# Decoder layer: self-attention, cross-attention, normalisation and two-group mixture of experts

A Trainium2 kernel in raw Bass, and a series of changes to it. Each change is traced through the code, then its result is given.

The first phase runs numbered double steps from `FROM` to `TO`; each engine unrolls its own queue, and `due(n, after, count)` says which batch a job serves at step n. The Tensor queue issues scores, projections, transposes and mixes. Most projection outputs rotate through three PSUM banks, in the order of the tuples `EVEN` and `ODD`, and `free_bank` waits until the earlier use of a bank has been moved out. Scalar takes exponentials and moves results, Vector masks, normalises, applies the norms and picks two experts per group, and Pool spreads keys, takes roots and scatters token rows to DRAM with indirect DMAs. Only semaphores that count finished instructions order the queues: `made` and `moved` count per batch, `maxed`, `exped`, `normed` and `turned` twice per step. A second phase then runs the experts on the scattered rows.

## The inputs

The reference program's inputs, by name, type and shape:

~~~text
x: float32 [128, 128, 256]
ctx_1024: float32 [128, 128, 256]
mask_BxSxS2_ik1: int32 [128, 128, 128]
L0_attn_w_q: float32 [16, 64, 256]
L0_attn_w_k: float32 [16, 64, 256]
L0_attn_w_v: float32 [16, 64, 256]
L0_attn_w_o: float32 [1024, 256]
L0_xattn_Wq: float32 [256, 256]
L0_xattn_bq: float32 [256]
L0_xattn_Wk: float32 [256, 256]
L0_xattn_bk: float32 [256]
L0_xattn_Wv: float32 [256, 256]
L0_xattn_bv: float32 [256]
L0_xattn_Wo: float32 [256, 256]
L0_xattn_bo: float32 [256]
L0_ffn_router_w0: float32 [256, 32]
L0_ffn_wg0: float32 [32, 256, 128]
L0_ffn_wu0: float32 [32, 256, 128]
L0_ffn_wd0: float32 [32, 128, 256]
L0_ffn_router_w1: float32 [256, 32]
L0_ffn_wg1: float32 [32, 256, 128]
L0_ffn_wu1: float32 [32, 256, 128]
L0_ffn_wd1: float32 [32, 128, 256]
~~~

## The kernel

This version passes the check below. Parts that the changes do not touch are left out, as marked.

~~~python
import math
from contextlib import ExitStack
import concourse.bass as bass
from concourse import mybir
F32 = mybir.dt.float32
F32R = mybir.dt.float32r
BF16 = mybir.dt.bfloat16
I32 = mybir.dt.int32
U32 = mybir.dt.uint32
ALU = mybir.AluOpType
ACT = mybir.ActivationFunctionType
AX = mybir.AxisListType
P = 128
D = 256
KC = D // P
H, DH = 16, 64
HD = H * DH
PAIRS = H // 2
XH = 16
XD = D // XH
XPC = P // XD
XHALF = XPC // 2
GH = 8
PH = GH // 2
E, TOPK, NGRP = 32, 2, 2
NE = E * NGRP
HID = 128
WCOL = KC * 2 * HID + D
HALF = E // 2
EPS = 1e-5
BIG = float(2.0 ** 100)
SLOTS = NGRP * TOPK
# ... lines 33 to 36 left out
    def live(self, lag):
        return not isinstance(self.u, int) or self.first <= self.item(lag) < self.last
# ... lines 39 to 50 left out
    def turn(self, lag):
        return self.u + (self.p - lag - self.base) // self.n
def at(number, n, first, last):
    return When(number // n, number % n, n, first, last)
def wait(eng, sem, value):
    if isinstance(value, int) and value <= 0:
        return
    eng.wait_ge(sem, value)
# ... lines 59 to 61 left out
    def done(self, instruction):
        self.n += 1
        assert self.n <= self.size
        instruction.then_inc(self.sem, 1)
    def need(self, n=None):
        self.eng.wait_ge(self.sem, self.base + (self.n if n is None else n))
def spread(ap, axis, n):
    a = ap.unsqueeze(axis)
    shape = list(a.shape)
    shape[axis] = n
    return a.broadcast_to(shape)
EVEN = ("qk0", "o2", "qk1", "x1t", "v1", "xq", "xv", "xy")
ODD = ("qk2", "x2t", "o1", "route", "qk3", "xk", "rank", "v0", "xy")
QK = ("qk0", "qk1", "qk2", "qk3")
AFTER = dict(qk0=-4, qk1=-4, qk2=-3, qk3=-3, v0=-1, v1=0, o1=3, xk=3, x1t=4, xq=4, xv=4, o2=8, x2t=9, route=9, rank=11)
CROSS = 5
JBANKS = 3
def due(n, after, count):
    b, odd = divmod(n - after, 2)
    return b if not odd and 0 <= b < count else None
def use_of(n, name):
    return n // 2 * len(EVEN + ODD) + ((len(EVEN) + ODD.index(name)) if n % 2 else EVEN.index(name))
def bank_of(n, name):
    return use_of(n, name) % JBANKS
def bank_before(n, name, nb):
    for use in range(use_of(n, name) - JBANKS, use_of(n, name) - 6 * len(EVEN + ODD), -JBANKS):
        pair, place = divmod(use, len(EVEN + ODD))
        then, prior = (2 * pair + 1, ODD[place - len(EVEN)]) if place >= len(EVEN) else (2 * pair, EVEN[place])
        if prior == "xy":
            if 0 <= then - 1 - CROSS < 2 * nb:
                return prior, then - CROSS
# ... lines 93 to 95 left out
def decoder_layer(nc, xT, x, cT, mask, wq, wk, wv, wo, xwq, xbq, xwk, xbk, xwv, xbv, xwo, xbo,
                  r0, g0, u0, d0, r1, g1, u1, d1, out):
    NB = x.shape[0]
    N = NB * P
    TILES = NB * TOPK + E
    NT = NGRP * TILES
    PACK = 4
    SPARE = 4
    ROW = D + 16
    CODE, OWNER = D, D + 1
    x2_d = nc.dram_tensor("x2_d", (N, D), F32).ap()
    xs_d = [nc.dram_tensor(f"xs{g}_d", (TILES * P, ROW), F32).ap() for g in range(NGRP)]
    y_d = nc.dram_tensor("y_d", (SPARE * P + N * SLOTS, D), F32).ap()
    y_of_token = y_d[SPARE * P:SPARE * P + N * SLOTS, :].rearrange("(t s) d -> t (s d)", s=SLOTS)
    acc_d = nc.dram_tensor("acc_d", (N, D), F32).ap()
    keep = ExitStack()
    with keep:
        def tile(stack, name, shape, dt=F32):
            return stack.enter_context(nc.sbuf_tensor(name, shape, dt))
        def sem(name):
            return keep.enter_context(nc.semaphore(name))
        banks = [keep.enter_context(nc.psum_tensor(f"bank{i}", [P, 512], F32)) for i in range(8)]
# ... lines 118 to 121 left out
        CHUNK = 8
        PLACES = 7 * CHUNK
        PIECES = 2 * KC + 1
        CHUNK_LOAD = 16 * PIECES
# ... lines 126 to 148 left out
        with ExitStack() as one:
# ... lines 150 to 211 left out
            SELF_BANKS, CROSS_BANKS, PV, JB = banks[0:2], banks[2:4], banks[4], banks[5:8]
            HALVES = (slice(0, P // 2), slice(P // 2, P))
# ... lines 214 to 241 left out
            W_IN = 12 * 16
            PLACED = 16 * SLOTS
            CLEAR = 16 * NGRP
            FIRST_CLEAR, LEAD = -1, 5
            FROM, TO = -4, 2 * NB + 13
# ... lines 247 to 258 left out
            HIGH_DONE = [(split_first, 1), (split_high, 1), (split_high, 2), (split_high, 3)]
            LOW_DONE = [(split_first, 2), (split_first, 3), (split_low, 1), (split_low, 2)]
# ... lines 261 to 263 left out
            def steps_of(double_step):
                for n in range(FROM, TO + 1):
                    double_step(n)
            def heads_of(m):
                return divmod(m, 2) if 0 <= m < 2 * NB else None
            def live(m):
                return 0 <= m < 2 * NB
            def job_of(n, name):
                return due(n, AFTER[name], NB)
            def key_slot(b):
                return (0, 1, 0, 2)[b % 4]
            PASSES = ((0, 0), (0, 1), (1, 0))
            def jb(n, name):
                return JB[bank_of(n, name)]
# ... lines 278 to 301 left out
            def split_pair(n):
                pair, rest = divmod(n + 5, 4)
                return pair if not rest and 1 <= pair < NB // 2 else None
            with nc.Block() as block:
                @block.sync
                def _(sp):
# ... lines 308 to 328 left out
                    def double_step(n):
                        pair = split_pair(n + 3)
                        if pair is not None:
                            sp.wait_ge(x_split, pair)
                            load_pair(pair)
                        b = due(n, 1, NB)
                        if b is not None:
                            wait(sp, made["xv"], b - 1)
                            sp.dma_start(cT_s[b % 2][:, :, :].rearrange("p k t -> p (k t)"),
                                         cT[bass.ds(b, 1), :, :].rearrange("o p n -> (o p) n")).then_inc(cT_in[b % 2], 16)
                        b = due(n, 2, NB)
                        if b is not None:
                            wait(sp, moved["o1"], b)
                            sp.dma_start(x_s[:, :], x[bass.ds(b, 1), :, :].rearrange("o p n -> (o p) n")).then_inc(x_in, 16)
                        b = due(n, 3, NB)
                        if b is not None:
                            wait(sp, xmask_ready, b)
                            sp.dma_start(mask_s[:, :], mask[bass.ds(b, 1), :, :].rearrange("o p n -> (o p) n")).then_inc(mask_in, 16)
                        b = due(n, 9, NB)
                        if b is not None:
                            sp.wait_ge(x2_ready, b + 1)
                            sp.dma_start(x2_d[bass.ds(b * P, P), :], x2[b % 2][:, :]).then_inc(x2_out[b % 2], 16)
                        if n % 2 == 0:
                            clear_blocks(n // 2)
                        if n == 2 * NB - 1:
                            sp.wait_ge(made["v1"], NB)
                            first_half(sp, 0)
                        if n == 2 * NB + 2:
                            sp.wait_ge(mixed, 2 * NB)
                            first_half(sp, 1)
# ... lines 359 to 373 left out
                def _(pool):
# ... lines 375 to 419 left out
                    def split_y(m):
# ... lines 421 to 423 left out
                        if g == 0:
                            wait(pool, made["o1"], b)
                        nc.gpsimd.tensor_copy(yT_p[0][:, c, :], yT[:, :, :]).then_inc(y_high, 1)
                        pool.wait_ge(y_high, m + 1)
                        nc.gpsimd.tensor_tensor(yT_p[1][:, c, :], yT[:, :, :], yT_p[0][:, c, :].bitcast(F32), ALU.subtract).then_inc(y_split, 1)
                    def spread_keys(b):
                        keys = xkD[:, b % 2, :, :, :]
                        pool.wait_ge(moved["xk"], b + 1)
                        for m in range(KC):
                            last = nc.gpsimd.tensor_tensor(keys[:, m, 1:XHALF, :], spread(keys[:, m, 0, :], 1, XHALF - 1),
# ... lines 434 to 436 left out
                        nc.gpsimd.tensor_tensor(keys[:, :, 0, :], keys[:, :, 0, :], spread(own_head[:, 0:1], 2, P).broadcast_to([P, KC, P]),
                                                ALU.mult).then_inc(xk_ready, 1)
                    def root(w, b):
                        pool.wait_ge(var_ready[w], b + 1)
                        nc.gpsimd.tensor_tensor(rs[:, w:w + 1], spread_v[:, w:w + 1], minus_half[:, :], ALU.pow).then_inc(rsqrt_ready[w], 1)
# ... lines 442 to 457 left out
                    def token_rows(b):
                        p = b % 2
                        wait(pool, placed[p], b // 2 * PLACED)
                        pool.wait_ge(x2_ready, b + 1)
                        nc.gpsimd.tensor_copy(xrow[p][:, :, 0:D], spread(x2[p][:, :], 1, SLOTS))
                        nc.gpsimd.tensor_scalar(xrow[p][:, :, CODE], code[:, :], float(b * P * SLOTS), None, ALU.add).then_inc(xrow_ready, 1)
                    def scatter(b, slots):
                        p = b % 2
                        if 0 in slots:
                            pool.wait_ge(xrow_ready, b + 1)
                            pool.wait_ge(place_ready, b + 1)
                            pool.wait_ge(owner_in, b + 1)
                            pool.wait_ge(cleared, CLEAR * clears_for(b))
                        for j in slots:
                            nc.gpsimd.indirect_dma_start(
                                xs_d[j // TOPK][:, :], bass.IndirectOffsetOnAxis(ap=place[p][:, j:j + 1].bitcast(U32), axis=0),
                                xrow[p][:, j, :], None).then_inc(placed[p], 16)
                    def double_step(n):
                        if live(n - 2):
                            split_y(n - 2)
                        b = due(n, 4, NB)
                        if b is not None:
                            spread_keys(b)
                        b = due(n, 14, NB)
                        if b is not None:
                            scatter(b, (2, 3))
                        b = due(n, 12, NB)
                        if b is not None:
                            open_blocks(b)
                        if split_pair(n) is not None:
                            x_low(split_pair(n))
                        b = due(n, 8, NB)
                        if b is not None:
                            root(1, b)
                        b = due(n, 3, NB)
                        if b is not None:
                            root(0, b)
                        b = due(n, 13, NB)
                        if b is not None:
                            scatter(b, (0, 1))
                        b = due(n, 4, NB)
                        if b is not None:
                            wait(pool, moved["o2"], b - 1)
                            pool.wait_ge(x1_ready, b + 1)
                            nc.gpsimd.tensor_tensor(x1b[b % 2][:, :], x1[b % 2][:, :], xbo_s[:, :], ALU.add).then_inc(x1b_ready, 1)
                        b = due(n, 10, NB)
                        if b is not None:
                            token_rows(b)
                    steps_of(double_step)
                    for p in (0, 1):
                        pool.wait_ge(placed[p], PLACED * (NB // 2))
                @block.tensor
                def _(pe):
                    def chunks(out_ap, lhs, rhs, n=KC):
                        for k in range(n):
                            last = nc.tensor.matmul(out_ap, lhs(k), rhs(k), start=(k == 0), stop=(k == n - 1))
                        return last
                    def split_chunks(out_ap, lhs, rhs, n):
                        todo = [(k, *hs) for k in range(n) for hs in PASSES]
                        for i, (k, a, b) in enumerate(todo):
                            last = nc.tensor.matmul(out_ap, lhs(a, k), rhs(b, k), start=(i == 0), stop=(i == len(todo) - 1))
                        return last
                    def free_bank(n, name):
                        prior = bank_before(n, name, NB)
                        if prior:
                            wait(pe, xyT_in if prior[0] == "xy" else moved[prior[0]], prior[1])
                    def job(n, name):
                        b = job_of(n, name)
                        if b is None:
# ... lines 527 to 558 left out
                        elif name in ("xq", "xk"):
                            if name == "xq":
                                pe.wait_ge(moved["x1t"], b + 1)
                                w, r = xwq_s, x1T
                            else:
                                pe.wait_ge(cT_in[p], (b // 2 + 1) * 16)
                                w, r = xwk_s, cT_s[p]
                            for m in range(KC):
                                last = chunks(o[:, m * P:(m + 1) * P], lambda k: w[:, k, m * P:(m + 1) * P], lambda k: r[:, k, :])
                        elif name == "route":
                            pe.wait_ge(moved["x2t"], b + 1)
                            last = chunks(o[:, 0:NE], lambda k: x2T[:, k, :], lambda k: router_s[:, k, :])
                        elif name == "rank":
                            pe.wait_ge(hot_ready, b + 1)
                            nc.tensor.matmul(o[:, 0:NE], before_b[:, :], hot_b[:, :, :].rearrange("p g e -> p (g e)"), start=True, stop=False)
                            nc.tensor.matmul(o[:, 0:NE], ones_b[:, :], picked[:, :], start=False, stop=True)
                            last = nc.tensor.matmul(o[:, NE:2 * NE], ones_b[:, :], picked[:, :], start=True, stop=True)
                        else:
                            last = chunks(o[:, 0:D], lambda k: cT_s[p][:, k, :], lambda k: xwv_s[:, k, :])
                        last.then_inc(made[name], 1)
                    def score(n):
                        b, g = heads_of(n)
                        if g == 0:
                            pe.wait_ge(moved["qk3"], b + 2 - b % 2)
                        if not live(n - 2):
                            wait(pe, maxed, 2 * n)
                            wait(pe, probT_in, 2 * (n - 1))
                        for pair in range(PH):
                            for side in (0, 1):
                                last = nc.tensor.matmul(SELF_BANKS[side][:, pair * P:(pair + 1) * P], qT[HALVES[side], b % 4, g * PH + pair, :],
                                                        kT[HALVES[side], key_slot(b), g * PH + pair, :], start=True, stop=True)
                        last.then_inc(scores, 1)
                    def cross_score(x):
                        b, c = heads_of(x)
                        if c == 0:
                            pe.wait_ge(moved["xq"], b + 1)
                            pe.wait_ge(xk_ready, b + 1)
                        if not live(x - 2):
                            wait(pe, xmaxed, 2 * x)
                            wait(pe, xprobT_in, 2 * (x - 1))
                        for side in (0, 1):
                            last = nc.tensor.matmul(CROSS_BANKS[side][:, :], xqT[b % 2][HALVES[side], c, :],
                                                    xkD[HALVES[side], b % 2, c, :, :].rearrange("p h k -> p (h k)"), start=True, stop=True)
                        last.then_inc(xscores, 1)
                    def turn(n, side):
                        if not live(n - 1):
                            return
                        pe.wait_ge(normed, 2 * (n - 1) + side + 1)
                        if live(n):
                            pe.wait_ge(maxed, 2 * n + side + 1)
                        else:
                            wait(pe, probT_in, 2 * (n - 2) + side + 1)
                        for i in range(PH):
                            last = nc.tensor.transpose(SELF_BANKS[side][:, i * P:(i + 1) * P], prob[:, (n - 1) % 2, side * PH + i, :], ident[:, :])
                        last.then_inc(turned, 1)
                    def cross_turn(n, side):
                        x = n - CROSS
                        if not live(x - 1):
                            return
                        pe.wait_ge(xnormed, 2 * (x - 1) + side + 1)
                        if live(x):
                            pe.wait_ge(xmaxed, 2 * x + side + 1)
                        else:
                            wait(pe, xprobT_in, 2 * (x - 2) + side + 1)
                        for i in range(PH):
                            last = nc.tensor.transpose(CROSS_BANKS[side][:, i * P:(i + 1) * P], xprob[:, (x - 1) % 2, side * PH + i, :], ident[:, :])
                        last.then_inc(xturned, 1)
                    def mix(n):
                        if not live(n - 1):
                            return
                        b, g = heads_of(n - 1)
                        pe.wait_ge(probT_in, 2 * n)
                        wait(pe, yT_in, n - 1)
                        if g == 0:
                            pe.wait_ge(moved["v1"], b + 1)
                        for pair in range(PH):
                            for side in (0, 1):
                                f = (g * GH + 2 * pair + side) * DH
                                last = nc.tensor.matmul(PV[HALVES[side], pair * P:(pair + 1) * P], v_s[b % 2][:, f:f + DH],
                                                        probT[:, side * PH + pair, :], start=True, stop=True)
                        last.then_inc(mixed, 1)
                    def cross_mix(n):
                        x = n - 1 - CROSS
                        if not live(x):
                            return
                        b, c = heads_of(x)
                        pe.wait_ge(xprobT_in, 2 * x + 2)
                        free_bank(n, "xy")
                        if c == 0:
                            pe.wait_ge(moved["xv"], b + 1)
                        for j in range(XHALF):
                            for side in (0, 1):
                                last = nc.tensor.matmul(jb(n, "xy")[HALVES[side], 0:P], xvD[b % 2][:, 2 * c + side, j * 4 * XD:(j + 1) * 4 * XD],
                                                        xprobT[:, side * PH + j, :], start=(j == 0), stop=(j == XHALF - 1))
                        last.then_inc(xmixed, 1)
                    def double_step(n):
                        if n == 0:
                            pe.wait_ge(weights_in, W_IN)
                            pe.wait_ge(consts, 26)
                        if live(n):
                            score(n)
                        if live(n - CROSS):
                            cross_score(n - CROSS)
                        if n % 2 == 0:
                            job(n, "qk0")
                            turn(n, 0)
                            job(n, "o2")
                            turn(n, 1)
                            job(n, "qk1")
                            cross_turn(n, 0)
                            job(n, "x1t")
                            cross_turn(n, 1)
                            job(n, "v1")
                            job(n, "xq")
                            job(n, "xv")
                        else:
                            job(n, "qk2")
                            turn(n, 0)
                            job(n, "x2t")
                            turn(n, 1)
                            job(n, "o1")
                            cross_turn(n, 0)
                            job(n, "route")
                            job(n, "qk3")
                            cross_turn(n, 1)
                            job(n, "xk")
                            job(n, "rank")
                            job(n, "v0")
                        mix(n)
                        cross_mix(n)
                    steps_of(double_step)
                @block.scalar
                def _(act):
                    for n in (1, 2, 3):
                        weight_high(nc.scalar.copy, act, n)
                    act.wait_ge(weights_in, W_IN)
                    act.wait_ge(consts, 26)
                    def four_exponentials(dst, src_bias, acc, side):
                        for h in range(side * PH, (side + 1) * PH):
# ... lines 698 to 700 left out
                    def exponentials(n, side):
                        if live(n):
                            act.wait_ge(maxed, 2 * n + side + 1)
                            four_exponentials(prob[:, n % 2, :, :], negmax[n % 2], total[n % 2], side).then_inc(exped, 1)
                    def cross_exponentials(n, side):
                        x = n - CROSS
                        if live(x):
                            act.wait_ge(xmaxed, 2 * x + side + 1)
                            four_exponentials(xprob[:, x % 2, :, :], xnegmax[x % 2], xtotal[x % 2], side).then_inc(xexped, 1)
                    def move_turned(n, side):
                        if live(n - 1):
                            act.wait_ge(turned, 2 * (n - 1) + side + 1)
                            nc.scalar.copy(four(probT, side), SELF_BANKS[side][:, :]).then_inc(probT_in, 1)
                    def move_cross_turned(n, side):
                        x = n - 1 - CROSS
                        if live(x):
                            act.wait_ge(xturned, 2 * x + side + 1)
                            nc.scalar.copy(four(xprobT, side), CROSS_BANKS[side][:, :]).then_inc(xprobT_in, 1)
                    def move_y(n):
                        y = n - 2
# ... lines 721 to 725 left out
                        if live(x):
                            act.wait_ge(xmixed, x + 1)
                            nc.scalar.copy(xyT[:, x % 2, :], jb(n - 1, "xy")[:, 0:P]).then_inc(xyT_in, 1)
                    def move_qk(n, name):
                        b = job_of(n, name)
# ... lines 731 to 733 left out
                        if is_key(b):
                            nc.scalar.copy(keys(b, name), products(n, name)).then_inc(moved[name], 1)
                        else:
                            nc.scalar.mul(queries(b, name), products(n, name), DH ** -0.5).then_inc(moved[name], 1)
                    def move_v(n, name):
                        b = job_of(n, name)
                        if b is not None:
                            f = 512 * int(name[1])
                            act.wait_ge(made[name], b + 1)
                            nc.scalar.copy(v_s[b % 2][:, f:f + 512], jb(n, name)[:, :]).then_inc(moved[name], 1)
                    def owners(n):
                        b = due(n, 10, NB)
# ... lines 746 to 750 left out
                    def soften(n):
                        b = due(n, AFTER["route"], NB)
                        if b is not None:
                            act.wait_ge(moved["route"], b + 1)
                            nc.scalar.activation(soft[:, :], below[:, :], ACT.Exp).then_inc(soft_ready, 1)
                    def move_xk(n):
# ... lines 757 to 759 left out
                        if b == 0:
                            act.wait_ge(*LOW_DONE[2])
                        act.wait_ge(made["xk"], b + 1)
                        for m in range(KC):
                            last = nc.scalar.activation(xkD[:, b % 2, m, 0, :], jb(n, "xk")[:, m * P:(m + 1) * P], ACT.Identity,
                                                        bias=xbk_s[:, m:m + 1])
                        last.then_inc(moved["xk"], 1)
                    def double_step(n):
                        move_y(n)
                        cross_exponentials(n - 1, 1)
                        exponentials(n, 0)
                        move_turned(n, 0)
                        move_qk(n, "qk2" if n % 2 else "qk0")
                        exponentials(n, 1)
                        move_turned(n, 1)
                        if n % 2 == 0:
                            move_qk(n, "qk1")
                            cross_exponentials(n, 0)
                            move_cross_turned(n, 0)
                            move_cross_turned(n, 1)
                            move_v(n, "v1")
                            owners(n)
                        else:
                            cross_exponentials(n, 0)
                            move_cross_turned(n, 0)
                            move_qk(n, "qk3")
                            move_cross_turned(n, 1)
                            soften(n)
                            move_xk(n)
                            move_v(n, "v0")
                    steps_of(double_step)
                @block.vector
                def _(dve):
                    def x_split_high(pair):
                        dve.wait_ge(xT_in, (pair + 1) * 32)
                        nc.vector.tensor_copy(xT_p[pair % 2][0][:, :, :, :], xT_s[:, :, :, :]).then_inc(x_high, 1)
# ... lines 796 to 807 left out
                    def masked(n):
                        if not live(n):
                            return
                        if n == 0:
                            dve.wait_ge(*LOW_DONE[3])
                        dve.wait_ge(scores, n + 1)
                        wait(dve, turned, 2 * (n - 1))
                        for side in (0, 1):
                            four_masked(prob[:, n % 2, :, :], SELF_BANKS[side], causal, negmax[n % 2], side).then_inc(maxed, 1)
                    def cross_masked(n):
                        x = n - CROSS
                        if not live(x):
                            return
                        b, c = heads_of(x)
                        if c == 0:
                            dve.wait_ge(xmask_ready, b + 1)
                        dve.wait_ge(xscores, x + 1)
                        wait(dve, xturned, 2 * (x - 1))
                        for side in (0, 1):
                            four_masked(xprob[:, x % 2, :, :], CROSS_BANKS[side], xmask[b % 2], xnegmax[x % 2], side).then_inc(xmaxed, 1)
                    def normalise(n, side):
                        if not live(n):
                            return
                        h, count = slice(side * PH, (side + 1) * PH), 2 * n + side + 1
                        dve.wait_ge(exped, count)
                        nc.vector.reciprocal(inv[:, h], total[n % 2][:, h]).then_inc(inv_ready, 1)
                        dve.wait_ge(inv_ready, count)
                        nc.vector.tensor_tensor(prob[:, n % 2, h, :], prob[:, n % 2, h, :], spread(inv[:, h], 2, P), ALU.mult).then_inc(normed, 1)
                    def cross_normalise(n, side):
                        x = n - CROSS
                        if not live(x):
                            return
                        h, count = slice(side * PH, (side + 1) * PH), 2 * x + side + 1
                        dve.wait_ge(xexped, count)
                        nc.vector.reciprocal(xinv[:, h], xtotal[x % 2][:, h]).then_inc(xinv_ready, 1)
                        dve.wait_ge(xinv_ready, count)
                        nc.vector.tensor_tensor(xprob[:, x % 2, h, :], xprob[:, x % 2, h, :], spread(xinv[:, h], 2, P), ALU.mult).then_inc(xnormed, 1)
                    def move_transposed(n, name):
                        b = job_of(n, name)
                        if b is not None:
                            dve.wait_ge(made[name], b + 1)
                            dst = x1T if name == "x1t" else x2T
                            nc.vector.tensor_copy(dst[:, :, :].rearrange("p k t -> p (k t)"), jb(n, name)[:, 0:D]).then_inc(moved[name], 1)
                    def residual(n, name, w, step, total_s, other, ready, count):
                        b = job_of(n, name)
                        steps = Steps(dve, step, 2, b)
                        dve.wait_ge(made[name], b + 1)
                        dve.wait_ge(ready, count)
                        nc.vector.tensor_tensor(total_s[:, :], jb(n, name)[:, 0:D], other[:, :], ALU.add).then_inc(moved[name], 1)
                        dve.wait_ge(moved[name], b + 1)
                        steps.done(nc.vector.bn_stats(stats[:, w, :], total_s[:, :]))
                        return steps
                    def variance(steps, w):
                        steps.need()
                        steps.done(nc.vector.bn_aggr(mv[:, w, :], stats[:, w, :]))
                        steps.need()
                        nc.vector.tensor_scalar(spread_v[:, w:w + 1], mv[:, w, 1:2], EPS, None, ALU.add).then_inc(var_ready[w], 1)
                    def rank_moves(n):
                        b = due(n, 11, NB)
                        if b is None:
                            return
                        dve.wait_ge(made["rank"], b + 1)
                        rank, count = (jb(n, "rank")[:, c:c + NE].rearrange("p (g e) -> p g e", g=NGRP) for c in (0, NE))
                        wait(dve, first_ready, b)
                        nc.vector.tensor_tensor(beyond[:, :, :], rank, blocks[:, :, :], ALU.is_ge)
                        nc.vector.tensor_tensor(rank_first[:, :, :], rank, first[:, :, :], ALU.add)
                        nc.vector.tensor_tensor(opens, count, blocks[:, :, :], ALU.is_gt).then_inc(moved["rank"], 1)
                        dve.wait_ge(moved["rank"], b + 1)
                        nc.vector.tensor_tensor_scan(*(a[:, :, :].rearrange("p g e -> p (g e)") for a in (free_block, same_group, opened)), 0.0,
                                                     ALU.mult, ALU.add).then_inc(filled, 1)
                    def place_tokens(n):
                        b = due(n, 12, NB)
                        if b is None:
                            return
                        p = b % 2
                        steps = Steps(dve, place_step, 2, b)
                        dve.wait_ge(rows_of_ready, b + 1)
                        steps.done(nc.vector.tensor_tensor(hot[p][:, :, :, :], hot[p][:, :, :, :],
                                                           spread(rows_of[:, :, :], 2, TOPK), ALU.mult))
                        steps.need(1)
                        steps.done(nc.vector.tensor_reduce(rank_b[:, :], hot[p][:, :, :, :].rearrange("p g k e -> p (g k) e"), AX.X, ALU.add))
                        steps.need(2)
                        nc.vector.tensor_scalar(place[p][:, :], rank_b[:, :], float(P), None, ALU.mult).then_inc(place_ready, 1)
                    def top_two(n):
                        b = job_of(n, "route")
                        if b is None:
                            return
                        steps = Steps(dve, route_step, 6, b)
                        dve.wait_ge(made["route"], b + 1)
                        lg = jb(n, "route")[:, 0:NE].rearrange("p (g e) -> p g e", g=NGRP)
                        for g in range(NGRP):
                            steps.done(nc.vector.max(top8[:, g, :], lg[:, g, :]))
                        steps.need()
                        for g in range(NGRP):
                            steps.done(nc.vector.max_index(top8i[:, g, :], top8[:, g, :], lg[:, g, :]))
                        steps.done(nc.vector.tensor_tensor(below[:, NE:NE + NGRP], top8[:, :, 1], top8[:, :, 0], ALU.subtract))
                        nc.vector.tensor_tensor(below[:, 0:NE].rearrange("p (g e) -> p g e", g=NGRP), lg,
                                                top8[:, :, 0:1].broadcast_to([P, NGRP, E]), ALU.subtract).then_inc(moved["route"], 1)
                        steps.need(4)
                        steps.done(nc.vector.tensor_copy(choice[b % 2][:, :, :], top8i[:, :, 0:TOPK]))
                    def weigh(n):
                        b = due(n, 10, NB)
                        if b is None:
                            return
                        steps = Steps(dve, weigh_step, 4, b)
                        w_batch = weight[:, bass.ds(b, 1), :].rearrange("p o (g k) -> p (o g) k", g=NGRP)
                        dve.wait_ge(route_step, b * 6 + 6)
                        steps.done(nc.vector.tensor_tensor(hot[b % 2][:, :, :, :].rearrange("p g k e -> p (g k) e"), spread(iota_e[:, :], 1, SLOTS),
                                                           spread(choice[b % 2][:, :, :].rearrange("p g k -> p (g k)"), 2, E), ALU.is_equal))
                        dve.wait_ge(soft_ready, b + 1)
                        steps.done(nc.vector.tensor_reduce(soft_sum[:, :], soft[:, 0:NE].rearrange("p (g e) -> p g e", g=NGRP), AX.X, ALU.add))
                        steps.need(1)
                        steps.done(nc.vector.tensor_tensor(hot_b[:, :, :], hot[b % 2][:, :, 0, :], hot[b % 2][:, :, 1, :], ALU.add))
                        steps.need(2)
                        steps.done(nc.vector.reciprocal(soft_inv[:, :], soft_sum[:, :]))
                        steps.need(3)
                        nc.vector.tensor_tensor(picked[:, :], picked[:, :], hot_b[:, :, :].rearrange("p g e -> p (g e)"), ALU.add).then_inc(hot_ready, 1)
                        steps.need(4)
                        nc.vector.tensor_scalar(w_batch[:, :, 0], soft_inv[:, :], 1.0 / NGRP, None, ALU.mult)
                        nc.vector.scalar_tensor_tensor(w_batch[:, :, 1], soft[:, NE:NE + NGRP], 1.0 / NGRP, soft_inv[:, :], ALU.mult, ALU.mult)
                    def even_step(n):
                        masked(n)
                        cross_masked(n)
                        cross_normalise(n - 1, 1)
                        b2 = job_of(n, "o2")
                        if b2 is not None:
                            steps2 = residual(n, "o2", 1, norm2_step, sum2, x1b[b2 % 2], x1b_ready, b2 + 1)
                        normalise(n, 0)
                        if b2 is not None:
                            variance(steps2, 1)
                        move_transposed(n, "x1t")
                        normalise(n, 1)
                        if b2 is not None:
                            dve.wait_ge(rsqrt_ready[1], b2 + 1)
                            wait(dve, x2_out[b2 % 2], b2 // 2 * 16)
                            wait(dve, xrow_ready, b2 - 1)
                            nc.vector.tensor_scalar(x2[b2 % 2][:, :], sum2[:, :], mv[:, 1, 0:1], rs[:, 1:2],
                                                    ALU.subtract, ALU.mult).then_inc(x2_ready, 1)
                        weigh(n)
                        cross_normalise(n, 0)
                        b = job_of(n, "xq")
                        if b is not None:
                            dve.wait_ge(made["xq"], b + 1)
                            for m in range(KC):
                                last = nc.vector.tensor_scalar(xqT[b % 2][:, m, :], jb(n, "xq")[:, m * P:(m + 1) * P], xbq_s[:, m:m + 1],
                                                               XD ** -0.5, ALU.add, ALU.mult)
                            last.then_inc(moved["xq"], 1)
                            dve.wait_ge(mask_in, (b + 1) * 16)
                            nc.vector.tensor_scalar(xmask[b % 2][:, :], mask_s[:, :], 0.0, -BIG, ALU.is_equal, ALU.mult).then_inc(xmask_ready, 1)
                            dve.wait_ge(made["xv"], b + 1)
                            nc.vector.tensor_tensor(
                                xvD[b % 2][:, :, :].rearrange("p h (j d) -> p h j d", j=XHALF)[:, :, :, 0:XD],
                                jb(n, "xv")[:, 0:D].rearrange("p (h j d) -> p h j d", h=2 * KC, j=XHALF),
                                xbv_s[:, :].rearrange("p (h j d) -> p h j d", h=2 * KC, j=XHALF), ALU.add).then_inc(moved["xv"], 1)
                    def odd_step(n):
                        masked(n)
                        cross_masked(n)
                        cross_normalise(n - 1, 1)
                        move_transposed(n, "x2t")
                        normalise(n, 0)
                        if split_pair(n) is not None:
                            wait(dve, made["v1"], 2 * split_pair(n) - 2)
                            x_split_high(split_pair(n))
                        normalise(n, 1)
                        b1 = job_of(n, "o1")
                        if b1 is not None:
                            steps1 = residual(n, "o1", 0, norm1_step, sum1, x_s, x_in, (b1 + 1) * 16)
                            variance(steps1, 0)
                        top_two(n)
                        if b1 is not None:
                            dve.wait_ge(rsqrt_ready[0], b1 + 1)
                            wait(dve, x1b_ready, b1 - 1)
                            nc.vector.tensor_scalar(x1[b1 % 2][:, :], sum1[:, :], mv[:, 0, 0:1], rs[:, 0:1],
                                                    ALU.subtract, ALU.mult).then_inc(x1_ready, 1)
                        place_tokens(n - 1)
                        rank_moves(n)
                        cross_normalise(n, 0)
                    def double_step(n):
                        odd_step(n) if n % 2 else even_step(n)
                    steps_of(double_step)
        with ExitStack() as two:
            def sb(name, shape, dt=F32):
                return tile(two, name, shape, dt)
            sb("moe_room", [P, PLACES, WCOL])
            assert nc.sbuf_base == moe_at + PLACES * WCOL * 4
            PLACE_BITS = PLACES.bit_length()
            assert PACK == 4 and PACK * PLACE_BITS <= 24
            NQ, NX, NTO, NR, NS = 4, 10, 8, 4, 8
            assert NTO == 2 * NQ
            FIRST, COMBINE, FINAL, STORE = E + 10, 4, 9, 16
            LAST_CHUNK = TILES + 11
            STEPS = NT + E
# ... lines 1000 to 1018 left out
            XB, GB, HB, YB = banks[0:2], banks[2:4], banks[4], banks[5:7]
# ... lines 1020 to 1029 left out
            LATER = {}
# ... lines 1031 to 1245 left out
_INS = ["xT", "x", "cT", "mask", "wq", "wk", "wv", "wo", "xwq", "xbq", "xwk", "xbk", "xwv", "xbv", "xwo", "xbo",
        "r0", "g0", "u0", "d0", "r1", "g1", "u1", "d1"]
def kernel(x, ctx_1024, mask_BxSxS2_ik1, L0_attn_w_q, L0_attn_w_k, L0_attn_w_v, L0_attn_w_o, L0_xattn_Wq, L0_xattn_bq,
# ... lines 1249 to 1275 left out
    aps = [nc.dram_tensor(n, arrays[n].shape, mybir.dt.from_np(arrays[n].dtype), kind="ExternalInput").ap() for n in _INS]
    out = nc.dram_tensor("out", tuple(x.shape), F32, kind="ExternalOutput").ap()
# ... lines 1278 to 1281 left out
~~~

## The check

Each version is built for the chip and then run in the instruction-level simulator with its race detector on. The run must end, and the outputs must be finite and agree with the reference within bounds. A version can fail by a data race (a PSUM bank conflict among them), a semaphore race, a deadlock, NaN or inf, wrong values, a read of memory that it has not written, or a refusal by the build. The simulator fills memory that was never written with NaN and refuses most reads of bytes that still belong to an earlier tile.

## Change 1, to the kernel above

~~~diff
--- before.py
+++ after.py
@@ -71,7 +71,7 @@
     shape[axis] = n
     return a.broadcast_to(shape)
 EVEN = ("qk0", "o2", "qk1", "x1t", "v1", "xq", "xv", "xy")
-ODD = ("qk2", "x2t", "o1", "route", "qk3", "xk", "rank", "v0", "xy")
+ODD = ("qk2", "x2t", "o1", "qk3", "route", "rank", "xk", "v0", "xy")
 QK = ("qk0", "qk1", "qk2", "qk3")
 AFTER = dict(qk0=-4, qk1=-4, qk2=-3, qk3=-3, v0=-1, v1=0, o1=3, xk=3, x1t=4, xq=4, xv=4, o2=8, x2t=9, route=9, rank=11)
 CROSS = 5
@@ -579,10 +579,10 @@
                     def score(n):
                         b, g = heads_of(n)
                         if g == 0:
-                            pe.wait_ge(moved["qk3"], b + 2 - b % 2)
-                        if not live(n - 2):
-                            wait(pe, maxed, 2 * n)
-                            wait(pe, probT_in, 2 * (n - 1))
+                            for name in QK:
+                                pe.wait_ge(moved[name], b + 2 - b % 2)
+                        wait(pe, maxed, 2 * n)
+                        wait(pe, probT_in, 2 * (n - 1))
                         for pair in range(PH):
                             for side in (0, 1):
                                 last = nc.tensor.matmul(SELF_BANKS[side][:, pair * P:(pair + 1) * P], qT[HALVES[side], b % 4, g * PH + pair, :],
@@ -593,9 +593,8 @@
                         if c == 0:
                             pe.wait_ge(moved["xq"], b + 1)
                             pe.wait_ge(xk_ready, b + 1)
-                        if not live(x - 2):
-                            wait(pe, xmaxed, 2 * x)
-                            wait(pe, xprobT_in, 2 * (x - 1))
+                        wait(pe, xmaxed, 2 * x)
+                        wait(pe, xprobT_in, 2 * (x - 1))
                         for side in (0, 1):
                             last = nc.tensor.matmul(CROSS_BANKS[side][:, :], xqT[b % 2][HALVES[side], c, :],
                                                     xkD[HALVES[side], b % 2, c, :, :].rearrange("p h k -> p (h k)"), start=True, stop=True)
@@ -630,6 +629,7 @@
                         pe.wait_ge(probT_in, 2 * n)
                         wait(pe, yT_in, n - 1)
                         if g == 0:
+                            pe.wait_ge(moved["v0"], b + 1)
                             pe.wait_ge(moved["v1"], b + 1)
                         for pair in range(PH):
                             for side in (0, 1):
@@ -671,18 +671,18 @@
                             job(n, "v1")
                             job(n, "xq")
                             job(n, "xv")
+                            job(n, "rank")
                         else:
                             job(n, "qk2")
                             turn(n, 0)
                             job(n, "x2t")
                             turn(n, 1)
+                            job(n, "qk3")
+                            cross_turn(n, 0)
                             job(n, "o1")
-                            cross_turn(n, 0)
+                            cross_turn(n, 1)
                             job(n, "route")
-                            job(n, "qk3")
-                            cross_turn(n, 1)
                             job(n, "xk")
-                            job(n, "rank")
                             job(n, "v0")
                         mix(n)
                         cross_mix(n)
@@ -963,11 +963,12 @@
                         masked(n)
                         cross_masked(n)
                         cross_normalise(n - 1, 1)
+                        normalise(n, 0)
                         move_transposed(n, "x2t")
-                        normalise(n, 0)
                         if split_pair(n) is not None:
                             wait(dve, made["v1"], 2 * split_pair(n) - 2)
                             x_split_high(split_pair(n))
+                        place_tokens(n - 1)
                         normalise(n, 1)
                         b1 = job_of(n, "o1")
                         if b1 is not None:
@@ -979,7 +980,6 @@
                             wait(dve, x1b_ready, b1 - 1)
                             nc.vector.tensor_scalar(x1[b1 % 2][:, :], sum1[:, :], mv[:, 0, 0:1], rs[:, 0:1],
                                                     ALU.subtract, ALU.mult).then_inc(x1_ready, 1)
-                        place_tokens(n - 1)
                         rank_moves(n)
                         cross_normalise(n, 0)
                     def double_step(n):
~~~

The ODD bank rotation, the Tensor queue's odd-step job order and the Vector queue's odd-step order change, job(n, "rank") moves to the even branch, and several Tensor waits are added or made unconditional. Two things are to be checked: whether job_of(n, "rank") yields every batch on the steps that call it, and whether each free_bank wait names a use that the Tensor queue issued earlier.

`AFTER["rank"]` is 11, and `due` returns None whenever n - 11 is odd. The edited Tensor queue calls `job(n, "rank")` only under `if n % 2 == 0`, so `job_of` gives None at every call. No rank matmul is issued, and `made["rank"]` stays at 0. On the Vector queue `rank_moves(11)` serves b = 0 and executes `dve.wait_ge(made["rank"], b + 1)`, which needs 1. It stays there, ahead of its own increments of `moved["rank"]` and `filled`.

The rotation still holds a place for rank. A pair of steps has 8 + 9 = 17 uses, so rank of step 11 is use 5 * 17 + 8 + 5 = 98, and "xy" of step 11 is use 101, the next use of the same bank. `cross_mix(11)` calls `free_bank(n, "xy")`, and `bank_before` steps back by `JBANKS` to 98, a use that the Tensor queue never issued. Tensor waits there for `moved["rank"]`, Vector waits for `made["rank"]`, and no queue holds an instruction that raises `made["rank"]`.

Verdict: it deadlocks.

Result: the version deadlocked.

~~~text
DeadlockException: Deadlock detected!
simulate(): machine quiescent with 64 timeline(s) still parked — deadlock:
  core 0 I-10114: parked on DeviceAcquire { device: Engine { engine: PE, component: WAIT_STAGE }, role: OTHER, parts: DeviceParts { mask: 65535, mode: 0 } }
  core 0 I-10114: parked on SemWait { wait: SyncWait { sync_type: semaphore, id: 158, ant_name: Some("moved_rank"), wait_mode: sem_ge_imm, wait_value: Some(1), wait_reg: None }, receive_overhead_ns: 29 }
  core 0 I-10115: parked on DeviceAcquire { device: Engine { engine: PE, component: WAIT_STAGE }, role: OTHER, parts: DeviceParts { mask: 65535, mode: 0 } }
  core 0 I-10116: parked on DeviceAcquire { device: Engine { engine: PE, component: WAIT_STAGE }, role: OTHER, parts: DeviceParts { mask: 65535, mode: 0 } }
[cut]
~~~

## Change 2, to the kernel above

~~~diff
--- before.py
+++ after.py
@@ -489,12 +489,9 @@
                         b = due(n, 8, NB)
                         if b is not None:
                             root(1, b)
-                        b = due(n, 3, NB)
-                        if b is not None:
-                            root(0, b)
                         b = due(n, 13, NB)
                         if b is not None:
-                            scatter(b, (0, 1))
+                            scatter(b, (2, 3))
                         b = due(n, 4, NB)
                         if b is not None:
                             wait(pool, moved["o2"], b - 1)
@@ -503,6 +500,9 @@
                         b = due(n, 10, NB)
                         if b is not None:
                             token_rows(b)
+                        b = due(n, 3, NB)
+                        if b is not None:
+                            root(0, b)
                     steps_of(double_step)
                     for p in (0, 1):
                         pool.wait_ge(placed[p], PLACED * (NB // 2))
@@ -579,10 +579,10 @@
                     def score(n):
                         b, g = heads_of(n)
                         if g == 0:
-                            pe.wait_ge(moved["qk3"], b + 2 - b % 2)
-                        if not live(n - 2):
-                            wait(pe, maxed, 2 * n)
-                            wait(pe, probT_in, 2 * (n - 1))
+                            for name in QK:
+                                pe.wait_ge(moved[name], b + 2 - b % 2)
+                        wait(pe, maxed, 2 * n)
+                        wait(pe, probT_in, 2 * (n - 1))
                         for pair in range(PH):
                             for side in (0, 1):
                                 last = nc.tensor.matmul(SELF_BANKS[side][:, pair * P:(pair + 1) * P], qT[HALVES[side], b % 4, g * PH + pair, :],
~~~

On the Pool queue the step-13 scatter takes slots (2, 3) and root(0, b) moves behind token_rows, while score waits on all four QK moves and unconditionally on maxed and probT_in. Two things are to be checked: whether scatter sends each of the four slots once per batch, and whether every indirect DMA is preceded by the waits on xrow_ready, place_ready, owner_in and cleared.

`due(n, 13, NB)` and `due(n, 14, NB)` each give every batch once, and both calls now pass (2, 3). Slots 2 and 3 go out twice and slots 0 and 1 never. The count hides this: four DMAs of 16 still make `PLACED`, 64.

The four waits in `scatter` stand under `if 0 in slots:`, which (2, 3) never satisfies, so `pool.wait_ge(place_ready, b + 1)` is never executed. For batch 0, Pool step 13 issues two indirect DMAs whose offsets are columns 2 and 3 of `place[0]`. `place_tokens(12)` writes that buffer in Vector's `odd_step(13)`, after `dve.wait_ge(rsqrt_ready[0], b1 + 1)` with b1 = 5, a target of 6. The sixth increment comes from `root(0, 5)`, which Pool now queues in step 13 behind both DMAs.

The DMAs are therefore issued, with nothing to hold them, before Vector may start on batch 0's `place[0]`, and their offsets are read unwritten. The missing slots would only matter later, when the rows in `xs_d` are used.

Verdict: it reads memory that it has not written, or goes out of bounds.

Result: the version read memory that it had not written, or went out of bounds.

~~~text
RuntimeError: Attempt to read data for sbuf tensor place0 (id: 94) accessed memory that's uninitialized
~~~

## Change 3, to the kernel above

~~~diff
--- before.py
+++ after.py
@@ -593,9 +593,8 @@
                         if c == 0:
                             pe.wait_ge(moved["xq"], b + 1)
                             pe.wait_ge(xk_ready, b + 1)
-                        if not live(x - 2):
-                            wait(pe, xmaxed, 2 * x)
-                            wait(pe, xprobT_in, 2 * (x - 1))
+                        wait(pe, xmaxed, 2 * x)
+                        wait(pe, xprobT_in, 2 * (x - 1))
                         for side in (0, 1):
                             last = nc.tensor.matmul(CROSS_BANKS[side][:, :], xqT[b % 2][HALVES[side], c, :],
                                                     xkD[HALVES[side], b % 2, c, :, :].rearrange("p h k -> p (h k)"), start=True, stop=True)
@@ -630,6 +629,7 @@
                         pe.wait_ge(probT_in, 2 * n)
                         wait(pe, yT_in, n - 1)
                         if g == 0:
+                            pe.wait_ge(moved["v0"], b + 1)
                             pe.wait_ge(moved["v1"], b + 1)
                         for pair in range(PH):
                             for side in (0, 1):
@@ -671,6 +671,7 @@
                             job(n, "v1")
                             job(n, "xq")
                             job(n, "xv")
+                            job(n, "rank")
                         else:
                             job(n, "qk2")
                             turn(n, 0)
~~~

The cross_score waits become unconditional, mix also waits on moved["v0"], and the even branch of the Tensor queue gains a job(n, "rank") call beside the odd one. Two things are to be checked: whether job returns at even n before "rank" is looked up in EVEN, and whether xmaxed 2 * x and xprobT_in 2 * (x - 1) depend only on work issued before cross_score(x).

`job` starts with `b = job_of(n, name)` and `if b is None:`. For rank, `due(n, 11, NB)` is None at every even n, because n - 11 is odd. The queue already calls jobs that are not due, such as `job(n, "o2")` at n = -4, so that branch leaves without work and "rank" is never looked up in `EVEN`. The odd call stays and serves each batch at n = 11 + 2b.

For x = n - 5 with `live(x - 2)`, the Tensor queue has already met both targets. In step n - 1, `cross_turn(n - 1, 1)` waited for `xmaxed` at 2 * (x - 1) + 2 = 2x. `cross_mix(n - 1)` served x - 2 and waited for `xprobT_in` at 2 * (x - 2) + 2 = 2 * (x - 1). For x of 0 and 1 the waits were there before.

The `moved["v0"]` wait in `mix` serves b at n = 2b + 1. Tensor issues that v0 at step 2b - 1, and Scalar's `move_v` of the same step moves it, ahead of the v1 move of step 2b that `mix` already awaited, so the new wait adds no dependence.

Verdict: it passes the check.

Result: the version passed the check.

## Change 4, on top of change 3

~~~diff
--- before.py
+++ after.py
@@ -71,7 +71,7 @@
     shape[axis] = n
     return a.broadcast_to(shape)
 EVEN = ("qk0", "o2", "qk1", "x1t", "v1", "xq", "xv", "xy")
-ODD = ("qk2", "x2t", "o1", "route", "qk3", "xk", "rank", "v0", "xy")
+ODD = ("qk2", "x2t", "o1", "qk3", "route", "rank", "xk", "v0", "xy")
 QK = ("qk0", "qk1", "qk2", "qk3")
 AFTER = dict(qk0=-4, qk1=-4, qk2=-3, qk3=-3, v0=-1, v1=0, o1=3, xk=3, x1t=4, xq=4, xv=4, o2=8, x2t=9, route=9, rank=11)
 CROSS = 5
@@ -579,10 +579,10 @@
                     def score(n):
                         b, g = heads_of(n)
                         if g == 0:
-                            pe.wait_ge(moved["qk3"], b + 2 - b % 2)
-                        if not live(n - 2):
-                            wait(pe, maxed, 2 * n)
-                            wait(pe, probT_in, 2 * (n - 1))
+                            for name in QK:
+                                pe.wait_ge(moved[name], b + 2 - b % 2)
+                        wait(pe, maxed, 2 * n)
+                        wait(pe, probT_in, 2 * (n - 1))
                         for pair in range(PH):
                             for side in (0, 1):
                                 last = nc.tensor.matmul(SELF_BANKS[side][:, pair * P:(pair + 1) * P], qT[HALVES[side], b % 4, g * PH + pair, :],
@@ -671,7 +671,6 @@
                             job(n, "v1")
                             job(n, "xq")
                             job(n, "xv")
-                            job(n, "rank")
                         else:
                             job(n, "qk2")
                             turn(n, 0)
@@ -679,11 +678,11 @@
                             turn(n, 1)
                             job(n, "o1")
                             cross_turn(n, 0)
-                            job(n, "route")
                             job(n, "qk3")
                             cross_turn(n, 1)
+                            job(n, "route")
+                            job(n, "rank")
                             job(n, "xk")
-                            job(n, "rank")
                             job(n, "v0")
                         mix(n)
                         cross_mix(n)
@@ -964,11 +963,12 @@
                         masked(n)
                         cross_masked(n)
                         cross_normalise(n - 1, 1)
+                        normalise(n, 0)
                         move_transposed(n, "x2t")
-                        normalise(n, 0)
                         if split_pair(n) is not None:
                             wait(dve, made["v1"], 2 * split_pair(n) - 2)
                             x_split_high(split_pair(n))
+                        place_tokens(n - 1)
                         normalise(n, 1)
                         b1 = job_of(n, "o1")
                         if b1 is not None:
@@ -980,7 +980,6 @@
                             wait(dve, x1b_ready, b1 - 1)
                             nc.vector.tensor_scalar(x1[b1 % 2][:, :], sum1[:, :], mv[:, 0, 0:1], rs[:, 0:1],
                                                     ALU.subtract, ALU.mult).then_inc(x1_ready, 1)
-                        place_tokens(n - 1)
                         rank_moves(n)
                         cross_normalise(n, 0)
                     def double_step(n):
~~~

ODD and the Tensor queue's odd-step jobs are reordered together, the even-step rank call goes, score's waits widen, and the Vector queue runs normalise(n, 0) and place_tokens earlier. Two things are to be checked: whether each free_bank wait under the new ODD is met by work not queued behind it, and whether rows_of_ready can reach place_tokens(n - 1) without normalise(n, 1) having run.

The new odd queue order is qk2, x2t, o1, qk3, route, rank, xk, v0, xy, which is `ODD` itself, so a use three places back is always issued earlier. With all jobs due, qk2, x2t and o1 follow xq, xv and xy of the even step. In the odd step qk3 follows qk2, route follows x2t, rank follows o1, xk follows qk3, v0 follows route and xy follows rank. Vector moves x2t, o1, route and rank in that order, and Scalar moves qk2 before qk3. `rank_moves(n)` also sits behind `rsqrt_ready[0]`, which Pool's `root(0, b)` raises from `variance`, ahead on Vector.

`place_tokens(n - 1)` serves the batch that Pool's `open_blocks` takes at step n - 1, after `rank_moves(n - 2)`. On Pool `root(1, b)` of step n - 1 stands behind `open_blocks`, and Vector's `even_step(n - 1)` already waited for its `rsqrt_ready[1]`, so `open_blocks` does not need `normalise(n, 1)`. For the last two batches no o2 is due at step n - 1, but there n is at least 2 * NB + 9 and `normalise(n, 1)` returns at once.

In `score`, `turn(n - 1, 1)` already waited for `maxed` 2n and `mix(n - 1)` for `probT_in` 2 * (n - 1). The four QK moves needed at n = 2b finish by Scalar's step 2b - 1.

Verdict: it passes the check.

Result: the version passed the check.

## Change 5, on top of change 4

~~~diff
--- before.py
+++ after.py
@@ -968,20 +968,20 @@
                         if split_pair(n) is not None:
                             wait(dve, made["v1"], 2 * split_pair(n) - 2)
                             x_split_high(split_pair(n))
-                        place_tokens(n - 1)
                         normalise(n, 1)
+                        cross_normalise(n, 0)
                         b1 = job_of(n, "o1")
                         if b1 is not None:
                             steps1 = residual(n, "o1", 0, norm1_step, sum1, x_s, x_in, (b1 + 1) * 16)
+                        top_two(n)
+                        if b1 is not None:
                             variance(steps1, 0)
-                        top_two(n)
+                        cross_normalise(n, 1)
                         if b1 is not None:
                             dve.wait_ge(rsqrt_ready[0], b1 + 1)
                             wait(dve, x1b_ready, b1 - 1)
                             nc.vector.tensor_scalar(x1[b1 % 2][:, :], sum1[:, :], mv[:, 0, 0:1], rs[:, 0:1],
                                                     ALU.subtract, ALU.mult).then_inc(x1_ready, 1)
-                        rank_moves(n)
-                        cross_normalise(n, 0)
                     def double_step(n):
                         odd_step(n) if n % 2 else even_step(n)
                     steps_of(double_step)
~~~

In odd_step the calls to place_tokens and rank_moves are taken out, cross_normalise(n, 0) moves forward, top_two precedes variance, and a cross_normalise(n, 1) call is added. Two things are to be checked: whether filled and place_ready are still raised for every batch that open_blocks and scatter serve, and whether each side 1 of xprob is normalised once, given even_step's cross_normalise(n - 1, 1).

`rank_moves` carries the increments of `moved["rank"]` and `filled`, and `place_tokens` that of `place_ready`. Neither `odd_step` nor `even_step` calls them now, so those counts stay at 0. Their first use falls at step 11 or after.

For an odd step n, `odd_step` now runs `cross_normalise(n, 1)`, and `even_step(n + 1)` still runs its line `cross_normalise(n - 1, 1)`, with its own n, for the same x. The first case is n = 5, x = 0. The first call ends with a `tensor_tensor` that reads `xinv[:, 4:8]` and raises `xnormed`. In `even_step(6)` the second call waits for `xexped` at 2, already met, and its `reciprocal` writes `xinv[:, 4:8]`.

Between them `cross_masked(6)` has x = 1, so its `xturned` target is 0 and `wait` skips it. `xscores`, `scores` and the `turned` count of 10 that `masked(6)` awaits come from instructions issued before Tensor's `cross_turn(6, 1)`, which is where step 6 waits for that `xnormed`. No wait covers the read, so the write races with it. The repeated reciprocal gives equal values, but the repeated multiply also scales side 1 of `xprob` twice.

Verdict: it fails with a data race.

Result: the version failed with a data race.

~~~text
RaceCondition: Single-core race (core 0)
WRITE(xinv) without proper synchronization with prior op READ(xinv) which is DVE instruction #160, but this WRITE is only synchronized with DVE instructions through #159.
Prior Instruction I-52860 : DVE TensorTensor wait:S[xinv_ready]>=2 out=[dt.float32@xprob_set+512:[[2048, 128], [1, 512]]] in=[dt.float32@xprob_set+512:[[2048, 128], [1, 512]], dt.float32@xinv_set+4:[[8, 128], [1, 4], [0, 128]]] op=AluOpType.mult  update:S[xnormed]++1
Current Instruction I-52883 : DVE Reciprocal wait:S[xexped]>=2 out=[dt.float32@xinv_set+4:[[8, 128], [1, 4]]] in=[dt.float32@xtotal0_set+4:[[8, 128], [1, 4]]]  update:S[xinv_ready]++1
~~~

## Change 6, on top of change 4

~~~diff
--- before.py
+++ after.py
@@ -935,7 +935,7 @@
                         normalise(n, 0)
                         if b2 is not None:
                             variance(steps2, 1)
-                        move_transposed(n, "x1t")
+                        weigh(n)
                         normalise(n, 1)
                         if b2 is not None:
                             dve.wait_ge(rsqrt_ready[1], b2 + 1)
@@ -943,7 +943,7 @@
                             wait(dve, xrow_ready, b2 - 1)
                             nc.vector.tensor_scalar(x2[b2 % 2][:, :], sum2[:, :], mv[:, 1, 0:1], rs[:, 1:2],
                                                     ALU.subtract, ALU.mult).then_inc(x2_ready, 1)
-                        weigh(n)
+                        move_transposed(n, "x1t")
                         cross_normalise(n, 0)
                         b = job_of(n, "xq")
                         if b is not None:
@@ -959,10 +959,11 @@
                                 xvD[b % 2][:, :, :].rearrange("p h (j d) -> p h j d", j=XHALF)[:, :, :, 0:XD],
                                 jb(n, "xv")[:, 0:D].rearrange("p (h j d) -> p h j d", h=2 * KC, j=XHALF),
                                 xbv_s[:, :].rearrange("p (h j d) -> p h j d", h=2 * KC, j=XHALF), ALU.add).then_inc(moved["xv"], 1)
+                        cross_normalise(n, 1)
                     def odd_step(n):
+                        rank_moves(n)
                         masked(n)
                         cross_masked(n)
-                        cross_normalise(n - 1, 1)
                         normalise(n, 0)
                         move_transposed(n, "x2t")
                         if split_pair(n) is not None:
~~~

On the Vector queue weigh and the x1t move trade places, cross_normalise side 1 of even steps moves from odd_step to the end of even_step, and rank_moves is also called first in odd_step. Two things are to be checked: whether rank_moves runs once per batch so that moved["rank"] and filled count correctly, and whether the Tensor queue can issue rank before masked(n) raises maxed.

`odd_step` now holds two calls of `rank_moves(n)`: the new one at its head and the one kept ahead of `cross_normalise(n, 0)`. Each call with a batch due raises `moved["rank"]` once and `filled` once, so a batch would count two where `moved["rank"]` is awaited at b + 1. That needs the head call to return first.

At n = 11 the head call serves b = 0 and waits for `made["rank"]` at 1. On the Tensor queue, rank of step 11 comes after qk2, `turn(n, 0)`, x2t, `turn(n, 1)`, o1, both `cross_turn` calls, qk3 and route. With more than five batches, steps 10 and 11 are live, and `turn(11, 0)` waits for `maxed` at 2 * 11 + 0 + 1 = 23. `masked` of steps 0 to 10 has raised 22.

The missing increment is side 0 of `masked(11)`, the next call in `odd_step(11)` after the head `rank_moves`. Vector holds `masked` behind `made["rank"]`, Tensor holds rank behind `maxed`, and both queues issue in order. Neither count can move again.

Verdict: it deadlocks.

Result: the version deadlocked.

~~~text
DeadlockException: Deadlock detected!
simulate(): machine quiescent with 32 timeline(s) still parked — deadlock:
  core 0 I-10017: parked on DeviceAcquire { device: Engine { engine: PE, component: WAIT_STAGE }, role: OTHER, parts: DeviceParts { mask: 65535, mode: 0 } }
  core 0 I-10017: parked on SemWait { wait: SyncWait { sync_type: semaphore, id: 115, ant_name: Some("maxed"), wait_mode: sem_ge_imm, wait_value: Some(23), wait_reg: None }, receive_overhead_ns: 29 }
  core 0 I-10018: parked on DeviceAcquire { device: Engine { engine: PE, component: WAIT_STAGE }, role: OTHER, parts: DeviceParts { mask: 65535, mode: 0 } }
  core 0 I-10019: parked on DeviceAcquire { device: Engine { engine: PE, component: WAIT_STAGE }, role: OTHER, parts: DeviceParts { mask: 65535, mode: 0 } }
[cut]
~~~
